# Reordering the first batch's adapter products (z and bu) and their evacuation across the tensor, scalar and vector queues

A Trainium2 kernel in raw Bass, reviewed for correctness before it was run.

## The reference

~~~python
import numpy as np
import jax
import jax.numpy as jnp
def _softmax(x, axis=-1):
    return jax.nn.softmax(x, axis=axis)
def _gelu(x):
    return jax.nn.gelu(x, approximate=True)
def _silu(x):
    return jax.nn.silu(x)
def _sigmoid(x):
    return jax.nn.sigmoid(x)
def _layernorm(x, axis=-1, eps=1e-05):
    m = jnp.mean(x, axis=axis, keepdims=True)
    v = jnp.var(x, axis=axis, keepdims=True)
    return (x - m) / jnp.sqrt(v + eps)
def _scatter_add(tgt, idx, src, axis=0):
    return tgt.at[idx].add(src)
def _segment_sum(src, seg, n):
    return jax.ops.segment_sum(src, seg, n)
kernel_name = 'mk_adaln_ffn_d2_seqx_r4_f29fa9'
def setup_inputs(seed: int=0):
    np.random.seed(seed)
    _w = jnp.asarray
    def _rec_inputs():
        import jax
        import jax.numpy as jnp
        _rk = jax.random.key(seed)
        x = -7.109e-05 + 0.9999 * jax.random.normal(jax.random.fold_in(_rk, 1), (8, 256, 1024), jnp.float32)
        _lenS = 256 - jax.random.randint(jax.random.fold_in(_rk, 7), (8,), 0, max(1, 256 // 4) + 1, jnp.int32)
        _lenS2 = 256 - jax.random.randint(jax.random.fold_in(_rk, 8), (8,), 0, max(1, 256 // 4) + 1, jnp.int32)
        condB_thresholds = jax.random.uniform(jax.random.fold_in(_rk, 11), (8,), jnp.float32, 0.0, 1.82799)
        condB_deltas = jax.random.uniform(jax.random.fold_in(_rk, 12), (8,), jnp.float32, 0.0, 0.0232459)
        condB_zeropoints = jax.random.uniform(jax.random.fold_in(_rk, 13), (8,), jnp.float32, 0.0, 243)
        itok_B_0_2 = jax.random.randint(jax.random.fold_in(_rk, 14), (8,), 0, 3, jnp.int32)
        return (x, condB_thresholds, condB_deltas, condB_zeropoints, itok_B_0_2)
    x, condB_thresholds, condB_deltas, condB_zeropoints, itok_B_0_2 = _rec_inputs()
    def _L0_cond_setup():
        import jax, jax.numpy as jnp
        import numpy as np
        N_LEVELS = 64
        key = jax.random.key(seed)
        k1, k2, k3, k4 = jax.random.split(key, 4)
        x = jax.random.normal(k1, (4, 1024, 1024), dtype=jnp.float32)
        G = 4
        thresholds = jnp.sort(jax.random.uniform(k2, (G,), minval=0.2, maxval=3.0))[::-1].astype(jnp.float32)
        deltas = (jax.random.uniform(k3, (G,)) * 0.02 + 0.005).astype(jnp.float32)
        zero_points = jnp.round(jax.random.uniform(k4, (G,)) * (N_LEVELS - 1)).astype(jnp.float32)
        return {'x': x, 'thresholds': thresholds, 'deltas': deltas, 'zero_points': zero_points}
    _L0_cond_all = _L0_cond_setup()
    _L0_cond_in = {k: v for k, v in _L0_cond_all.items() if k in ()}
    del _L0_cond_all
    def _L0_ffn_setup():
        import jax, jax.numpy as jnp
        import numpy as np
        LORA_SCALE = 16.0 / jnp.sqrt(16.0)
        TOP_K = 2
        key = jax.random.key(seed)
        k1, k2, k3, k4 = jax.random.split(key, 4)
        B_, S, D, O, E, R = (4, 512, 1024, 1024, 4, 16)
        x = jax.random.normal(k1, (B_, S, D), dtype=jnp.float32)
        router_w = jax.random.normal(k2, (E, D), dtype=jnp.float32) * 0.02
        A = jax.random.normal(k3, (E, R, D), dtype=jnp.float32) * 0.02
        B = jax.random.normal(k4, (O,), dtype=jnp.float32)
        B = jax.random.normal(k4, (E, O, R), dtype=jnp.float32) * 0.02
        return {'x': x, 'router_w': router_w, 'A': A, 'B': B}
    _L0_ffn_all = _L0_ffn_setup()
    _L0_ffn_in = {k: v for k, v in _L0_ffn_all.items() if k in ('router_w', 'A', 'B')}
    del _L0_ffn_all
    def _L1_cond_setup():
        import jax, jax.numpy as jnp
        import numpy as np
        B, S, D_IN, D_OUT = (4, 512, 1024, 1024)
        R, NUM_LABELERS = (32, 5)
        LORA_SCALING = 16 / 32
        key = jax.random.key(seed)
        k1, k2, k3, k4, k5 = jax.random.split(key, 5)
        x = jax.random.normal(k1, (B, S, D_IN), dtype=jnp.float32)
        labeler_index = jax.random.randint(k2, (B,), 0, NUM_LABELERS, dtype=jnp.int64)
        W = jax.random.normal(k3, (D_OUT, D_IN), dtype=jnp.float32) * 0.02
        lora_A = jax.random.normal(k4, (NUM_LABELERS, D_IN, R), dtype=jnp.float32) * 0.02
        lora_B_w = jax.random.normal(k5, (D_OUT, R), dtype=jnp.float32) * 0.02
        return {'x': x, 'labeler_index': labeler_index, 'W': W, 'lora_A': lora_A, 'lora_B_w': lora_B_w}
    _L1_cond_all = _L1_cond_setup()
    _L1_cond_in = {k: v for k, v in _L1_cond_all.items() if k in ('W', 'lora_A', 'lora_B_w')}
    del _L1_cond_all
    def _L1_ffn_setup():
        import jax, jax.numpy as jnp
        import numpy as np
        B, T, D_IN, D_OUT = (8, 512, 1024, 1024)
        N_LORAS, RANK = (16, 32)
        SCALING = 1.0
        key = jax.random.key(seed)
        ks = jax.random.split(key, 8)
        std = 1.0 / D_IN ** 0.5
        x = jax.random.normal(ks[0], (B, T, D_IN), dtype=jnp.float32)
        idx = jax.random.randint(ks[1], (B,), 0, N_LORAS)
        gate = jax.nn.one_hot(idx, N_LORAS, dtype=jnp.float32)
        kernel = jax.random.normal(ks[2], (D_IN, D_OUT), dtype=jnp.float32) * std
        bias = jnp.zeros((D_OUT,), dtype=jnp.float32)
        lora_A = jax.random.normal(ks[3], (N_LORAS, RANK, D_IN), dtype=jnp.float32) * std
        lora_B = jax.random.normal(ks[4], (N_LORAS, D_OUT, RANK), dtype=jnp.float32) * 0.01
        lora_A_shared = jax.random.normal(ks[5], (RANK, D_IN), dtype=jnp.float32) * std
        lora_B_shared = jax.random.normal(ks[6], (D_OUT, RANK), dtype=jnp.float32) * 0.01
        return {'x': x, 'gate': gate, 'kernel': kernel, 'bias': bias, 'lora_A': lora_A, 'lora_B': lora_B, 'lora_A_shared': lora_A_shared, 'lora_B_shared': lora_B_shared}
    _L1_ffn_all = _L1_ffn_setup()
    _L1_ffn_in = {k: v for k, v in _L1_ffn_all.items() if k in ('gate', 'kernel', 'bias', 'lora_A', 'lora_B', 'lora_A_shared', 'lora_B_shared')}
    del _L1_ffn_all
    return {'x': x, 'condB_thresholds': condB_thresholds, 'condB_deltas': condB_deltas, 'condB_zeropoints': condB_zeropoints, 'itok_B_0_2': itok_B_0_2, 'L0_ffn_router_w': _L0_ffn_in['router_w'], 'L0_ffn_A': _L0_ffn_in['A'], 'L0_ffn_B': _L0_ffn_in['B'], 'L1_cond_W': _L1_cond_in['W'], 'L1_cond_lora_A': _L1_cond_in['lora_A'], 'L1_cond_lora_B_w': _L1_cond_in['lora_B_w'], 'L1_ffn_gate': _L1_ffn_in['gate'], 'L1_ffn_kernel': _L1_ffn_in['kernel'], 'L1_ffn_bias': _L1_ffn_in['bias'], 'L1_ffn_lora_A': _L1_ffn_in['lora_A'], 'L1_ffn_lora_B': _L1_ffn_in['lora_B'], 'L1_ffn_lora_A_shared': _L1_ffn_in['lora_A_shared'], 'L1_ffn_lora_B_shared': _L1_ffn_in['lora_B_shared']}
def reference(x, condB_thresholds, condB_deltas, condB_zeropoints, itok_B_0_2, L0_ffn_router_w, L0_ffn_A, L0_ffn_B, L1_cond_W, L1_cond_lora_A, L1_cond_lora_B_w, L1_ffn_gate, L1_ffn_kernel, L1_ffn_bias, L1_ffn_lora_A, L1_ffn_lora_B, L1_ffn_lora_A_shared, L1_ffn_lora_B_shared):
    import jax
    import jax.numpy as jnp
    def _L0_cond_ref(x, thresholds, deltas, zero_points):
        import jax, jax.numpy as jnp
        import numpy as np
        N_LEVELS = 64
        G = thresholds.shape[0]
        gi = jnp.sum(jnp.abs(x)[..., None] <= thresholds, axis=-1)
        idx = jnp.minimum(gi, G - 1)
        d = deltas[idx]
        zp = zero_points[idx]
        x_quant = jnp.clip(jnp.round(x / d) + zp, 0, N_LEVELS - 1)
        x_dequant = (x_quant - zp) * d
        return jnp.where(gi == G, jnp.float32(0), x_dequant)
    def _L0_ffn_ref(x, router_w, A, B):
        import jax, jax.numpy as jnp
        import numpy as np
        LORA_SCALE = 16.0 / jnp.sqrt(16.0)
        TOP_K = 2
        D = x.shape[-1]
        flat = x.reshape(-1, D)
        logits = flat @ router_w.T
        topk_vals, topk_idx = jax.lax.top_k(logits, TOP_K)
        sparse = jnp.full_like(logits, -jnp.inf)
        rows = jnp.arange(logits.shape[0])[:, None]
        sparse = sparse.at[rows, topk_idx].set(topk_vals)
        gates = jax.nn.softmax(sparse, axis=-1)
        mid = jnp.einsum('tf,erf->ter', flat, A)
        all_deltas = jnp.einsum('ter,eor->teo', mid, B) * LORA_SCALE
        delta = jnp.einsum('te,teo->to', gates, all_deltas)
        return delta.reshape(*x.shape[:-1], -1)
    def _L1_cond_ref(x, labeler_index, W, lora_A, lora_B_w):
        import jax, jax.numpy as jnp
        import numpy as np
        B, S, D_IN, D_OUT = (4, 512, 1024, 1024)
        R, NUM_LABELERS = (32, 5)
        LORA_SCALING = 16 / 32
        base = jnp.einsum('bsi,oi->bso', x, W)
        labelers_A = lora_A[labeler_index]
        low = jnp.einsum('bsi,bir->bsr', x, labelers_A)
        delta = jnp.einsum('bsr,or->bso', low, lora_B_w) * LORA_SCALING
        return base + delta
    def _L1_ffn_ref(x, gate, kernel, bias, lora_A, lora_B, lora_A_shared, lora_B_shared):
        import jax, jax.numpy as jnp
        import numpy as np
        B, T, D_IN, D_OUT = (8, 512, 1024, 1024)
        N_LORAS, RANK = (16, 32)
        SCALING = 1.0
        base_out = jnp.matmul(x, kernel) + bias
        b = gate.shape[0]
        x_flat = x.reshape(b, -1, x.shape[-1])
        A_eff = jnp.einsum('bn,nri->bri', gate, lora_A)
        B_eff = jnp.einsum('bn,nor->bor', gate, lora_B)
        Ax = jnp.einsum('bri,bti->btr', A_eff, x_flat)
        delta_flat = jnp.einsum('bor,btr->bto', B_eff, Ax)
        Ax_s = jnp.einsum('ri,bti->btr', lora_A_shared, x_flat)
        delta_flat = delta_flat + jnp.einsum('or,btr->bto', lora_B_shared, Ax_s)
        delta = delta_flat.reshape(x.shape[:-1] + (kernel.shape[-1],))
        return base_out + (SCALING * delta).astype(base_out.dtype)
    x = x + _L0_ffn_ref(_L0_cond_ref(x, condB_thresholds, condB_deltas, condB_zeropoints), L0_ffn_router_w, L0_ffn_A, L0_ffn_B)
    x = x + _L1_ffn_ref(_L1_cond_ref(x, itok_B_0_2, L1_cond_W, L1_cond_lora_A, L1_cond_lora_B_w), L1_ffn_gate, L1_ffn_kernel, L1_ffn_bias, L1_ffn_lora_A, L1_ffn_lora_B, L1_ffn_lora_A_shared, L1_ffn_lora_B_shared)
    return x
_drawn_inputs = setup_inputs
def setup_inputs(seed=0):
    import zlib
    import numpy as np
    out = dict(_drawn_inputs(seed))
    spreads = {'L1_ffn_bias': (0.0, 0.1)}
    factors = {'L1_cond_lora_A': 2.748,
     'L1_cond_lora_B_w': 2.745,
     'L1_ffn_lora_A': 2.753,
     'L1_ffn_lora_B': 2.755,
     'L1_ffn_lora_A_shared': 2.772,
     'L1_ffn_lora_B_shared': 2.782}
    for name, (base, spread) in spreads.items():
        noise = np.random.default_rng([zlib.crc32(name.encode()), seed]).standard_normal(out[name].shape)
        drawn = base * np.exp(spread * noise) if base else spread * noise
        out[name] = jnp.asarray(drawn.astype(out[name].dtype))
    for name, factor in factors.items():
        out[name] = (out[name] * factor).astype(out[name].dtype)
    return out
~~~

## The kernel before

This version passed the check below.

Parts that the change does not touch are left out, as marked.

~~~python
import numpy as np
import concourse.bass as bass
from concourse import mybir
F32 = mybir.dt.float32
F32R = mybir.dt.float32r
I16 = mybir.dt.int16
I32 = mybir.dt.int32
U8 = mybir.dt.uint8
ALU = mybir.AluOpType
ACT = mybir.ActivationFunctionType
AX = mybir.AxisListType.X
P = 128
BATCH = 8
TOK = 256
TT = TOK // P
D = 1024
KT = D // P
G = 8
E, R0 = 4, 16
ER = E * R0
RT = ER + E
R = 32
NL = 16
RG = P // NL
NG = R // RG
LAB = 5
HALF = D // 2
HALVES = 2
STEPS = HALVES * KT
BG = P // R
LEVELS = 63.0
TOP_K = 2.0
ZSLOTS = 4
KPARTS = 4
WARM, WARMUPS = 256, 7
LORA0 = 4.0
LORA1 = 0.5
def build(nc, a, out_t, itok):
# ... lines 39 to 119 left out
    t_dram = nc.dram_tensor("t_dram", (R, BATCH, D), F32).ap()
    u_dram = nc.dram_tensor("u_dram", (BATCH, P, KT, R), F32).ap()
    bank = [nc.alloc_psum_tensor(f"bank{i}", [P, HALF], F32)[:] for i in range(8)]
# ... lines 123 to 156 left out
    t_made = sem("t_made")
    kfull, k_sum, kp_hi_made, kp_lo_made = sem("kfull"), sem("k_sum"), sem("kp_hi_made"), sem("kp_lo_made")
    w_hi_made, w_lo_made = sem("w_hi_made"), sem("w_lo_made")
    ufull, u_made = sem("ufull"), sem("u_made")
    ofull, p_hi_made, ofree = sem("ofull"), sem("p_hi_made"), sem("ofree")
    abs_made, levels_made, raised = sem("abs_made"), sem("levels_made"), sem("raised")
    valued, begun, masked, merged = sem("valued"), sem("begun"), sem("masked"), sem("merged")
    mid_made, gate_step, gap_made, exp_made = sem("mid_made"), sem("gate_step"), sem("gap_made"), sem("exp_made")
    gates_made = sem("gates_made")
    mg_made, mgt_full, mgt_made = sem("mg_made"), sem("mgt_full"), sem("mgt_made")
    x_hi_made, x_lo_made, x_neg_made, x_lo_in = (sem(n) for n in ("x_hi_made", "x_lo_made", "x_neg_made", "x_lo_in"))
    x_hi_in = [sem("x_hi_in0"), sem("x_hi_in1")]
    bet_hi_made, bet_lo_made, bpfull, bp_made = sem("bet_hi_made"), sem("bet_lo_made"), sem("bpfull"), sem("bp_made")
    bp_lo_made, bp_copied = sem("bp_lo_made"), sem("bp_copied")
    mg_zeroed = sem("mg_zeroed")
    bufull, bu_made, bu_step, bu_summed = sem("bufull"), sem("bu_made"), sem("bu_step"), sem("bu_summed")
    zfull, zt_made = sem("zfull"), sem("zt_made")
    ub_hi_made, ub_lo_made, z_copied, eye_made = sem("ub_hi_made"), sem("ub_lo_made"), sem("z_copied"), sem("eye_made")
    XPARTS = 2
    XK = KT // XPARTS
    RING = len(obank)
    CRING = len(cols)
    TILES = TT * HALVES
    OWN = BATCH * TILES - HALVES
    ZADD = 1
    AHEAD, HOLD = 2, 1
    LAGS = [(3, 4, 6, 7, 9, 10), (3, 4, 5, 5, 5, 6), (2, 4, 4, 6, 7, 8), (2, 3, 3, 4, 4, 6), (2, 4, 5, 6, 7, 8), (2, 3, 4, 5, 6, 8), (1, 2, 2, 4, 5, 6), (2, 2, 2, 2, 4, 5)]
    TAKEN = [0, 1, 1, 2, 2, 2, 1, 1, 0, 1, 1, 1, 1, 1, 1, 1, 1, 2]
    ORDER = [(c, g) for c in range(BATCH) for g in range(G)]
    SLOTS = STEPS + BATCH * KT
    LAST = STEPS + BATCH * KT - 8
    rest, room = len(ORDER) - AHEAD - sum(TAKEN), LAST + 1 - len(TAKEN)
    TAKEN += [(i + 1) * rest // room - i * rest // room for i in range(room)]
    TAKEN += [0] * (SLOTS - len(TAKEN))
    starts = [AHEAD + sum(TAKEN[:i]) for i in range(SLOTS + 1)]
    GROUPS = [ORDER[starts[i]:starts[i + 1]] for i in range(SLOTS)] + [[]]
    DONE = [max([-1] + [i for i in range(SLOTS) if (c, G - 1) in GROUPS[i]]) for c in range(BATCH)]
    MID, RANK, EXP, GATE, TURN, OUT = {}, {}, {}, {}, {}, {}
    for c, d in enumerate(DONE):
        mid_at, rank_at, exp_at, gate_at, turn_at, out_at = LAGS[c]
        MID[d + mid_at], RANK[d + rank_at], EXP[d + exp_at], GATE[d + gate_at], TURN[d + turn_at] = c, c, c, c, c
        OUT[d + out_at if c < ZSLOTS else max(d + out_at, STEPS + (c - ZSLOTS + 1) * KT)] = c
    OUT = {c: at for at, c in OUT.items()}
    OUT_AT = OUT
    OUT = {at: c for c, at in OUT_AT.items()}
    XAT, UHAT, ULAT, BUAT, ZAT, ZLAT = (0, 1), 2, 3, 4, 5, 7
    V_AT = (4, 10)
    AB_PARTS = [(0, slice(0, D)), (1, slice(0, HALF)), (1, slice(HALF, D))]
    LOADS = STEPS - 2
    TLAG = 3
    def step_of(m):
        return m if m < KT else m + 2
    def load_of(n):
        return n if n < KT else 2 * KT - 1 - n if n < KT + 2 else n - 2
    def tile_of(n):
        return n if n < KT else STEPS - 1 - n
    def side(n):
        return n % 2 if n < KT else (n + 1) % 2
    def former(m):
        return {KT: KT - 1, KT + 1: KT - 2}.get(m, m - 2)
    ZEND = [max(b * KT, OUT_AT[b] - STEPS, 3) for b in range(BATCH)]
    CLOSE = [max(b * KT + 1, ZEND[b] + HOLD) for b in range(BATCH)]
    LAG = 3
    TAKE = [max(2 * q + 1, CLOSE[q // TILES]) + LAG for q in range(BATCH * TILES)]
    READ = [0, 0] + [DONE[c - 2] + 2 for c in range(2, BATCH)]
    STORE = [TAKE[(i + 1) * HALVES - 1] + 1 for i in range(BATCH * TT - 1)]
    FILLS = (2, 3)
    def slot(b, j):
        return STEPS + b * KT + j
    HOMES = [[0, 1, 2, 3]]
    for c in range(1, BATCH):
        first, second, third, fourth = HOMES[-1]
        HOMES.append([third, fourth, second, first])
    def acc(c):
        return HOMES[c][0]
    def turn(c, g):
        return HOMES[c][0 if g == 0 else 1 + (g - 1) % 3]
    def group(g):
        return slice(G - 1 - g, G - g)
    x_v, w_v, k_v = a["xt"], a["w"], a["k"]
    KO = KT // KPARTS
    with nc.allow_non_contiguous_dma(reason="rows of 1 KB and small constants"), nc.Block() as block:
        @block.gpsimd
        def _(pool):
            def quant_input(c):
                if c == 1:
                    pool.wait_ge(w_in[0], 16 * 2)
                if c >= 2:
                    pool.wait_ge(levels_made, (c - 1) * G)
                    pool.wait_ge(abs_made, c - 1)
                pool.dma_start(xq[:, c % 2], x_v[c]).then_inc(xq_in[c % 2], 16)
            def fill(b):
                rows = a["bias"][0:1].to_broadcast([TT * P, D])
                pool.dma_start(out_t[b].rearrange("t p d -> (t p) d"), rows).then_inc(filled, 16)
            def add_tile(b, t):
                pool.wait_ge(filled, 16 * BATCH)
                pool.wait_ge(taken, b * TILES + (t + 1) * HALVES)
                pool.dma_start(out_t[b, t], ost[:, t], accum_op=ALU.add).then_inc(out_stored[t], 16)
            def x_round(c):
                if c == 1:
                    pool.wait_ge(ofull, STEPS)
                elif c == 2:
                    pool.wait_ge(x_lo_made, XPARTS)
                else:
                    pool.wait_ge(x_done, c - 2)
                pool.dma_start(x_hi[c % 3], x_v[c]).then_inc(x_hi_in[c % 2], 16)
            def x_rest(c, p):
                part = slice(p * XK, (p + 1) * XK)
                pool.wait_ge(x_neg_made, (c - 1) * XPARTS + p + 1)
                pool.dma_start(x_lo[:, c % 2, part], x_v[c][:, part], accum_op=ALU.add).then_inc(x_lo_in, 16)
            for c in range(1, BATCH):
                if READ[c] < STEPS:
                    quant_input(c)
                if c in FILLS:
                    for b in range(BATCH):
                        if FILLS.index(c) == b * len(FILLS) // BATCH:
                            fill(b)
            for q in range(BATCH * KT + LAG + 1):
                if q == 0:
                    x_round(1)
                if q % KT == 0 and q // KT + 2 < BATCH:
# ... lines 278 to 371 left out
        def _(act):
# ... lines 373 to 396 left out
            def quant(c, g):
                if g + 1 < G:
                    levels(c, g + 1)
                elif c + 1 < BATCH:
                    levels(c + 1, 0)
                raise_levels(c, g)
                if c and g == 0:
                    magnitude(c)
            def weight_hi(m):
                n = step_of(m)
                act.wait_ge(w_in[side(n)], 16 * (m // 2 + 1))
                if n >= 2:
                    act.wait_ge(ofull, n - 1)
                nc.scalar.activation(w_hi[side(n)], wst[side(n)], ACT.Copy).then_inc(w_hi_made, 1)
            def kp_split(h):
                for o in range(KT):
                    act.wait_ge(k_sum, h * KT + o + 1)
                    if h == 1 and o < KT - 1:
                        act.wait_ge(kp_read, o + 1)
                    elif h == 1:
                        act.wait_ge(ofull, KT)
                    if h == 1:
                        act.wait_ge(vfull, 1)
                    nc.scalar.activation(kp_hi[:, o], kst[:, o], ACT.Copy).then_inc(kp_hi_made, 1)
            def v_lo_rows(h):
                act.wait_ge(vfull, h + 1)
                for g in range(2):
                    act.wait_ge(t_stored[g], 16)
                nc.scalar.activation(tb[R:2 * R, 0, h * HALF:(h + 1) * HALF], vbank[h][0:R], ACT.Copy, scale=LORA1).then_inc(v_lo_made, 1)
            def v_copy():
                act.wait_ge(v_made, HALVES)
                nc.scalar.activation(tb[R:2 * R, 1], tb[R:2 * R, 0], ACT.Copy).then_inc(v_copied, 1)
            def bwp_hi():
                act.wait_ge(bw_in, 16)
                nc.scalar.activation(bwp_k[:, :, R:2 * R], bw[:, :, 0:R], ACT.Copy).then_inc(bwp_hi_made, 1)
            def gate_exp(c):
                act.wait_ge(gap_made, c + 1)
                nc.scalar.activation(expo, gap, ACT.Exp).then_inc(exp_made, 1)
            def gated_out(c):
                act.wait_ge(mgt_full, c + 1)
                if c >= ZSLOTS:
                    act.wait_ge(ofull, STEPS + (c - ZSLOTS + 1) * TILES)
                nc.scalar.activation(zt[2 * R:P, c % ZSLOTS], mgbank[ER:2 * ER, 0:TOK], ACT.Copy).then_inc(mgt_made, 1)
            def x_part(p):
                act.wait_ge(xs_in, 16)
                act.wait_ge(ofull, STEPS)
                part = slice(p * XK, (p + 1) * XK)
                nc.scalar.activation(x_hi[0][:, part], xs[:, part], ACT.Copy).then_inc(x_hi_made, 1)
            def x_neg(c, p):
                act.wait_ge(x_hi_in[c % 2], 16 * ((c + 1) // 2))
                if c == 1:
                    act.wait_ge(ofull, STEPS)
                else:
                    act.wait_ge(x_done, c - 1)
                part = slice(p * XK, (p + 1) * XK)
                nc.scalar.activation(x_lo[:, c % 2, part], x_hi[c % 3][:, part].bitcast(F32), ACT.Copy, scale=-1.0).then_inc(x_neg_made, 1)
            def ub_hi(c):
                act.wait_ge(ub_in[c % 2], 32 * (c // 2 + 1))
                if c:
                    act.wait_ge(z_read, c)
                else:
                    act.wait_ge(vfull, HALVES)
                nc.scalar.activation(ubp[:, :, 0], ub[:, c % 2], ACT.Copy).then_inc(ub_hi_made, 1)
            def z_copy(c):
                act.wait_ge(z_read, c + 1)
                if c >= ZSLOTS:
                    act.wait_ge(ofull, STEPS + (c - ZSLOTS + 1) * TILES)
                nc.scalar.activation(zt[0:2 * R, c % ZSLOTS], zbank[2 * R:P, 0:TOK], ACT.Copy).then_inc(z_copied, 1)
                if c:
                    act.wait_ge(zt_made, c)
                else:
                    act.wait_ge(bias_made, 1)
                nc.scalar.activation(zs, zbank[0:2 * R, 0:TOK], ACT.Copy).then_inc(z_copied, 1)
            def eyes():
                act.wait_ge(ident_made, 1)
                for i in range(2):
                    last = nc.scalar.activation(bu[0:2 * R, i], ident[0:2 * R, 0:2 * R].bitcast(F32), ACT.Copy)
                last.then_inc(eye_made, 1)
            def bu_out(c):
                act.wait_ge(bufull, c + 1)
                if c >= 2:
                    act.wait_ge(zfull, c - 1)
                nc.scalar.activation(bu[2 * R:P, c % 2], zsum[0:ER, TOK:TOK + 2 * R], ACT.Copy).then_inc(bu_made, 1)
            def bp_lo_out():
                for h in range(HALVES):
                    act.wait_ge(bpfull, h + 1)
                    for g in range(2, NG):
                        act.wait_ge(t_stored[g], 16)
                    nc.scalar.activation(tb[2 * R:P, 0, h * HALF:(h + 1) * HALF], sbank[h][0:ER], ACT.Copy).then_inc(bp_lo_made, 1)
            def bp_copy():
                act.wait_ge(bp_made, HALVES)
                nc.scalar.activation(tb[2 * R:P, 1], tb[2 * R:P, 0], ACT.Copy).then_inc(bp_copied, 1)
            def bias_hi():
                act.wait_ge(bias_in, 16)
                nc.scalar.activation(bias, bias_raw, ACT.Copy).then_inc(bias_hi_made, 1)
            def out_tile(n):
                c, (t, h) = n // TILES, divmod(n % TILES, HALVES)
                act.wait_ge(ofull, STEPS + n + 1)
                if c:
                    act.wait_ge(out_stored[t], 16 * c)
                nc.scalar.activation(ost[:, t, h * HALF:(h + 1) * HALF], cols[n % CRING], ACT.Copy).then_inc(taken, 1)
            def rows_out(n):
                g, h = divmod(n, HALVES)
                act.wait_ge(tfull, n + 1)
                at = g // 2 * 2 * R
                nc.scalar.activation(tst[at:at + 2 * R, g % 2, h * HALF:(h + 1) * HALF], tbank[g % 2][h * 2 * R:(h + 1) * 2 * R],
                                     ACT.Copy).then_inc(t_made, 1)
            for m in range(KT // 4):
                act.wait_ge(afull, m + 1)
                for i in range(2):
                    last = nc.scalar.activation(
                        aefft[:, 2 * m + i].rearrange("p (b g r) -> p b g r", b=BATCH, g=NG),
                        obank[m][:, i * BATCH * R:(i + 1) * BATCH * R].rearrange("p (g r b) -> p b g r", g=NG, b=BATCH), ACT.Copy)
                last.then_inc(afree, 1)
            act.wait_ge(ab_in, 16)
            for part in AB_PARTS:
                nc.scalar.activation(ab[(slice(None),) + part], ab_raw[(slice(None),) + part], ACT.Copy).then_inc(ab_hi_made, 1)
            weight_hi(0)
            kp_split(0)
            bwp_hi()
            act.wait_ge(ident_in, 16)
# ... lines 518 to 530 left out
            act.wait_ge(bwp_made, 1)
            weight_hi(1)
            u_out(0)
            p_out(0)
            for i in range(HALVES):
                rows_out(i)
            magnitude(0)
            levels(0, 1)
            u_out(1)
            raise_levels(0, 1)
            weight_hi(2)
            levels(0, 2)
            for n in range(STEPS):
                if n > 1 and n + 1 < STEPS and n + 1 not in (KT, KT + 1):
                    weight_hi(load_of(n + 1))
                if n == KT:
                    u_out(n - 1)
                if n > 1:
                    p_out(n - 1)
                if 1 < n <= NG:
                    for i in range(HALVES):
                        rows_out((n - 1) * HALVES + i)
                if n == KT - 1:
                    kp_split(1)
                if n - 1 in V_AT:
                    v_lo_rows(V_AT.index(n - 1))
                if n - 3 == V_AT[1]:
                    v_copy()
                if n == STEPS - 1:
                    act.wait_ge(ofull, STEPS - 1)
                    act.wait_ge(bet_in, 16)
                    nc.scalar.activation(betp[:, :, ER:2 * ER], bet[:, :, ER:2 * ER], ACT.Copy).then_inc(bet_hi_made, 1)
                if n in OUT:
                    gated_out(OUT[n])
                if n == STEPS - 2:
                    bias_hi()
                if n == 0:
                    for c, g in GROUPS[0]:
                        quant(c, g)
                if 1 < n < KT - 1:
                    u_out(n)
                for c, g in GROUPS[n + 1]:
                    quant(c, g)
                if n in EXP:
                    gate_exp(EXP[n])
            p_out(STEPS - 1)
            for p in range(XPARTS):
                x_part(p)
            ub_hi(0)
            for c, g in GROUPS[STEPS + 1]:
                quant(c, g)
            bp_lo_out()
            eyes()
            for q in range(BATCH * KT + LAG + 1):
                b, j = divmod(q, KT)
                if q == 2:
                    z_copy(0)
                if b + 1 < BATCH and j == ZLAT:
                    z_copy(b + 1)
                if q == 2:
                    bu_out(0)
                    bp_copy()
                for n in range(BATCH * TILES):
                    if TAKE[n] == q:
                        out_tile(n)
                if slot(b, j) in OUT:
                    gated_out(OUT[slot(b, j)])
                if 0 < q < BATCH * KT:
                    for c, g in GROUPS[slot(b, j) + 1]:
                        quant(c, g)
                if slot(b, j) in EXP:
                    gate_exp(EXP[slot(b, j)])
                if b + 1 < BATCH and j in XAT:
                    x_neg(b + 1, XAT.index(j))
                if b + 1 < BATCH and j == UHAT:
                    ub_hi(b + 1)
                if b + 1 < BATCH and j == BUAT:
                    bu_out(b + 1)
            for n in range(BATCH * TILES):
                if TAKE[n] > BATCH * KT + LAG:
                    out_tile(n)
        @block.vector
        def _(dve):
            def value(c, g):
                dve.wait_ge(raised, c * G + g + 1)
                v = val[:, turn(c, g)]
                nc.vector.tensor_scalar(v, v, width[:, group(g)], unshift[:, group(g)], ALU.min, ALU.add).then_inc(valued, 1)
            def mask(c, g):
                if g == 1:
                    if c:
                        dve.wait_ge(merged, c * (G - 1))
                elif g >= 3:
                    dve.wait_ge(merged, c * (G - 1) + g - 2)
                nc.vector.tensor_scalar(inside[:, g % 2], absx, thr[:, group(g)], None, ALU.is_gt).then_inc(masked, 1)
            def merge(c, g):
                dve.wait_ge(valued, c * G + g + 1)
                dve.wait_ge(masked, c * (G - 1) + g)
                if g == 1:
                    dve.wait_ge(begun, c + 1)
                else:
                    dve.wait_ge(merged, c * (G - 1) + g - 1)
                nc.vector.copy_predicated(val[:, acc(c)], inside[:, g % 2], val[:, turn(c, g)]).then_inc(merged, 1)
            def begin(c):
                dve.wait_ge(valued, c * G + 1)
                dve.wait_ge(abs_made, c + 1)
                nc.vector.scalar_tensor_tensor(val[:, acc(c)], absx, thr[:, group(0)], val[:, acc(c)],
                                               ALU.is_gt, ALU.mult).then_inc(begun, 1)
            def quant(c, g):
                value(c, g)
                if g == 0:
                    begin(c)
                if g + 1 < G:
                    mask(c, g + 1)
                if g:
                    merge(c, g)
            def weight_lo(m):
                n = step_of(m)
                dve.wait_ge(w_hi_made, m + 1)
                if n >= 2:
                    dve.wait_ge(ofull, n - 1)
                nc.vector.tensor_tensor(w_lo[side(n)], wst[side(n)], w_hi[side(n)].bitcast(F32), ALU.subtract).then_inc(w_lo_made, 1)
            def v_add(h):
# ... lines 653 to 675 left out
            dve.wait_ge(small_in, 16)
            nc.vector.max(thr, par[:, 0])
            nc.vector.reciprocal(inv, par[:, 1])
            nc.vector.tensor_scalar(width, par[:, 1], LEVELS, None, ALU.mult)
# ... lines 680 to 685 left out
            GATE_STEPS = 10
# ... lines 687 to 753 left out
            ab_lo(2)
            dve.wait_ge(bwp_hi_made, 1)
            nc.vector.tensor_tensor(bwp_k[:, :, 0:R], bw[:, :, 0:R], bwp_k[:, :, R:2 * R].bitcast(F32), ALU.subtract).then_inc(bwp_made, 1)
            value(0, 0)
            weight_lo(1)
            begin(0)
            mask(0, 1)
            quant(0, 1)
            def ranks(k):
                if k in RANK:
                    order(RANK[k])
                if k in GATE:
                    gate(GATE[k])
            def p_out(n):
                dve.wait_ge(p_hi_made, n + 1)
                h, i = n // KT, tile_of(n)
                if n < KT:
                    dve.wait_ge(tfull, n // HALVES * HALVES + HALVES)
                nc.vector.tensor_tensor(p_lo[:, h, i], obank[n % RING], p_hi[:, h, i].bitcast(F32), ALU.subtract).then_inc(ofree, 1)
            for n in range(STEPS):
                if 1 < n < KT:
                    k_add(1, n - 2)
                if n == KT:
                    k_add(1, KT - 1)
                    kp_lo_part(1)
                if n and n + 1 < STEPS and n + 1 not in (KT, KT + 1):
                    weight_lo(load_of(n + 1))
                if n:
                    p_out(n - 1)
                if n - 1 in V_AT:
                    v_add(V_AT.index(n - 1))
                if n == STEPS - 1:
                    dve.wait_ge(bet_hi_made, 1)
                    nc.vector.tensor_tensor(betp[:, :, 0:ER], bet[:, :, 0:ER], betp[:, :, ER:2 * ER].bitcast(F32), ALU.subtract).then_inc(bet_lo_made, 1)
                if n == KT - 1:
                    k_add(1, n - 1)
                for c, g in GROUPS[n]:
                    quant(c, g)
                ranks(n)
            p_out(STEPS - 1)
            for p in range(XPARTS):
                x_part(p)
            ub_lo(0)
            dve.wait_ge(bias_hi_made, 1)
            nc.vector.tensor_tensor(bias[R:2 * R], bias_raw[R:2 * R], bias[R:2 * R].bitcast(F32),
                                    ALU.subtract).then_inc(bias_made, 1)
            def bu_add(c):
                dve.wait_ge(bu_made, c + 1)
                row = bu[2 * R:P, c % 2]
                nc.vector.tensor_tensor(row, zsum[ER:2 * ER, TOK:TOK + 2 * R], row, ALU.add).then_inc(bu_step, 1)
                dve.wait_ge(bu_step, c + 1)
                nc.vector.tensor_tensor(row, zsum[ER:2 * ER, TOK + 2 * R:TOK + 4 * R], row, ALU.add).then_inc(bu_summed, 1)
            def z_sum(c):
                dve.wait_ge(zfull, c + 1)
                dve.wait_ge(z_copied, 2 * (c + 1))
                nc.vector.tensor_tensor(zt[0:2 * R, c % ZSLOTS], zsum[0:2 * R, 0:TOK], zs, ALU.add).then_inc(zt_made, 1)
            for b in range(BATCH):
                for j in range(KT):
                    if b * KT + j - ZADD in ZEND:
                        z_sum(ZEND.index(b * KT + j - ZADD))
                    if b == 0 and j == 2:
                        bu_add(0)
                    if b + 1 < BATCH and j == BUAT + 1:
                        bu_add(b + 1)
                    ranks(slot(b, j))
                    for c, g in GROUPS[slot(b, j)]:
                        quant(c, g)
                    if b == 0 and j == 0:
                        for h in range(HALVES):
                            bp_add(h)
                    if b + 1 < BATCH and j == ULAT:
                        ub_lo(b + 1)
        @block.tensor
        def _(pe):
            mm = nc.tensor.matmul
            gm = gmix.rearrange("p r b -> p (r b)")
            def keep_warm(n):
                for _ in range(n):
                    mm(obank[3][:, 0:WARM], warm[:, 0:P], warm, start=True, stop=True)
            pe.wait_ge(warm_made, 1)
            keep_warm(WARMUPS)
            pe.wait_ge(gmix_made, 1)
            def k_update(h, o):
                if h == 0 and o >= len(kfirst):
                    pe.wait_ge(k_sum, o - len(kfirst) + 2)
                elif h and o == 0:
                    pe.wait_ge(ab_lo_made, len(AB_PARTS))
                    pe.wait_ge(k_sum, KT)
                elif h and o == KT - 1:
                    pe.wait_ge(k_sum, KT + o - 1)
                elif h and o < KT - 2:
                    pe.wait_ge(k_sum, KT + o)
                elif h:
                    pe.wait_ge(t_made, HALVES * NG)
                mm(kbank[h][o], ab[:, 0, o * P:(o + 1) * P], ab[:, 1, h * HALF:(h + 1) * HALF],
                   start=True, stop=True).then_inc(kfull, 1)
            def v_product(h):
                pe.wait_ge(bwp_padded, 1)
                pe.wait_ge(t_made, NG * HALVES)
                pe.wait_ge(bwp_made, 1)
                pe.wait_ge(kp_lo_made, (h + 1) * KT)
                for o in range(KT):
                    mm(vbank[h][0:3 * R], bwp[:, 2 * R * o:2 * R * o + 3 * R], kp_hi[:, o], start=o == 0, stop=False)
                    last = mm(vbank[h][0:3 * R], bwp[:, 2 * R * o:2 * R * o + 3 * R], kp_lo[:, o], start=False, stop=o == KT - 1)
                last.then_inc(vfull, 1)
            for g in range(NG):
                pe.wait_ge(lora_in[g], 16)
                for o in range(KT):
                    at = o % 2 * BATCH * R + g * BATCH * RG
                    last = mm(obank[o // 2][:, at:at + BATCH * RG], la[:, g, o * P:(o + 1) * P], gm, start=True, stop=True)
                    if g == NG - 1 and o % 2:
                        last.then_inc(afull, 1)
            pe.wait_ge(bw_in, 16)
            for o in range(KT):
                if o < KT // 2:
                    pe.wait_ge(afree, o // 2 + 1)
                else:
                    pe.wait_ge(afree_late, o // 2 - KT // 4 + 1)
                last = mm(cbank[:, 0:BATCH * R], bw[:, o], aefft[:, o], start=o == 0, stop=o == KT - 1)
            last.then_inc(cfull, 1)
            def u_product(n):
# ... lines 875 to 919 left out
            def bu_begin(c):
# ... lines 921 to 926 left out
                for k in range(KT):
                    last = mm(zsum[:, TOK:TOK + 4 * R], betp[:, k], ubp[:, k].rearrange("p h c -> p (h c)"), start=k == 0, stop=k == KT - 1)
                last.then_inc(bufull, 1)
            def z_begin(c):
                t = c % 2
                if c:
# ... lines 933 to 1000 left out
                            k_update(1, n)
                    last.then_inc(ofull, 1)
                if n == 0:
                    u_adapters(0)
                if n < NG:
                    for i in range(HALVES):
                        table_product(n * HALVES + i)
                if n == KT - 1:
                    u_product(n)
                    u_adapters(n)
                if 0 < n < KT - 1:
                    k_update(1, n - 1)
                if n in V_AT:
                    v_product(V_AT.index(n))
                if n in MID and h:
                    mid(MID[n])
                if n in TURN:
                    gated_turn(TURN[n])
            pe.wait_ge(bet_lo_made, 1)
            pe.wait_ge(k_sum, HALVES * KT)
            for h in range(HALVES):
                for o in range(KT):
                    k = tile_of(h * KT + o)
                    pe.wait_ge(ofree, h * KT + o + 1)
                    mm(sbank[h], betp[:, k], p_hi[:, h, k], start=o == 0, stop=False)
                    last = mm(sbank[h], betp[:, k], p_lo[:, h, k], start=False, stop=o == KT - 1)
                last.then_inc(bpfull, 1)
            def close(n):
                c, (t, h) = n // TILES, divmod(n % TILES, HALVES)
                mm(cols[n % CRING], zt[:, c % ZSLOTS, t * P:(t + 1) * P], tb[:, c % 2, h * HALF:(h + 1) * HALF],
                   start=False, stop=True).then_inc(ofull, 1)
            for q in range(BATCH * KT):
                b, j = divmod(q, KT)
                n, part = divmod(q, 2)
                s, (t, h) = b % 2, divmod(n % TILES, HALVES)
                if q == 0:
                    pe.wait_ge(x_lo_made, XPARTS)
                elif j == 0:
                    pe.wait_ge(x_hi_in[b % 2], 16 * ((b + 1) // 2))
                    pe.wait_ge(x_lo_in, 16 * b * XPARTS)
                if part == 0:
                    if n < RING:
                        pe.wait_ge(ofree, STEPS)
                    elif n < CRING:
                        pe.wait_ge(bp_made, HALVES)
                    else:
                        pe.wait_ge(taken, n - CRING + 1)
                o, at = cols[n % CRING], slice(t * P, (t + 1) * P)
                if part == 0 and n >= OWN:
                    if n == OWN:
                        pe.wait_ge(ones_made, 1)
                        pe.wait_ge(bias_made, 1)
                    mm(o, ones, bias[:, h * HALF:(h + 1) * HALF], start=True, stop=False)
                for k in range(part * KT // 2, (part + 1) * KT // 2):
                    mm(o, x_hi[b % 3][:, k, at], p_hi[:, h, k], start=k == 0 and n < OWN, stop=False)
                    mm(o, x_hi[b % 3][:, k, at], p_lo[:, h, k], start=False, stop=False)
                    last = mm(o, x_lo[:, s, k, at], p_hi[:, h, k], start=False, stop=False)
                if j == KT - 1:
                    last.then_inc(x_done, 1)
                if q == 1:
                    bu_begin(0)
                    z_begin(0)
                if q in ZEND:
                    z_end(ZEND.index(q))
                if q in CLOSE:
                    c = CLOSE.index(q)
                    pe.wait_ge(zt_made, c + 1)
                    pe.wait_ge(tb_in[c % 2], 16 * (c // 2 + 1))
                    pe.wait_ge(v_made, HALVES)
                    pe.wait_ge(v_copied, 1)
                    pe.wait_ge(bp_made, HALVES)
                    if c:
                        pe.wait_ge(bp_copied, 1)
                    for m in range(c * TILES, min((c + 1) * TILES, (q + 1) // 2)):
                        close(m)
                elif part and q > CLOSE[b]:
                    close(n)
                if slot(b, j) in MID:
                    mid(MID[slot(b, j)])
                if slot(b, j) in TURN:
                    gated_turn(TURN[slot(b, j)])
                if b + 1 < BATCH and j == BUAT:
                    bu_begin(b + 1)
                if b + 1 < BATCH and j == ZAT:
                    z_begin(b + 1)
def kernel(**inputs):
    import concourse.bacc as bacc
    from concourse.bass_utils import run_bass_kernel_spmd
    v = {k: np.asarray(x) for k, x in inputs.items()}
    c = np.ascontiguousarray
    i4, i16 = np.arange(E), np.arange(P)
    before = np.broadcast_to((i4[None, :] < i4[:, None]).astype(np.float32), (P, TT, E, E))
    arrays = {
        "xt": c(v["x"].reshape(BATCH, TOK, KT, P).transpose(0, 3, 2, 1)),
        "small": c(np.concatenate([
            np.broadcast_to(np.concatenate([v["condB_thresholds"], v["condB_deltas"], v["condB_zeropoints"]]), (P, 3 * G)),
            np.tile(v["L1_ffn_gate"].T, (RG, 1)), (i16[:, None] // NL == np.arange(RG)[None, :]).astype(np.float32)], axis=1)),
        "ra": c(np.concatenate([v["L0_ffn_A"].reshape(ER, D), v["L0_ffn_router_w"]]).reshape(RT, KT, P).transpose(2, 1, 0)),
        "bet": c(np.tile(v["L0_ffn_B"].reshape(E, KT, P, R0).transpose(2, 1, 0, 3).reshape(P, KT, ER), (1, 1, 2))),
        "w": c(v["L1_cond_W"].reshape(KT, P, KT, P).transpose(2, 1, 0, 3)),
        "k": c(v["L1_ffn_kernel"].reshape(KT, P, HALVES, HALF).transpose(2, 1, 0, 3)),
        "ab": c(np.tile(np.stack([v["L1_ffn_lora_A_shared"], v["L1_ffn_lora_B_shared"].T], 1), (3, 1, 1))),
        "la": c(v["L1_ffn_lora_A"].transpose(1, 0, 2).reshape(NG, P, D).transpose(1, 0, 2)),
        "lb": c(v["L1_ffn_lora_B"].transpose(2, 0, 1).reshape(NG, P, D).transpose(1, 0, 2)),
        "bw": c(np.tile(v["L1_cond_lora_B_w"].reshape(KT, P, R).transpose(1, 0, 2), (1, 1, BG))),
        "al": c(v["L1_cond_lora_A"].reshape(LAB, KT, P, R).transpose(0, 2, 1, 3)),
        "alt": c(v["L1_cond_lora_A"].transpose(0, 2, 1)),
        "bias": c(np.where((i16 % P == 0)[:, None] | (i16 == R)[:, None], v["L1_ffn_bias"][None, :], np.float32(0))),
        "bdmask": (i16[:, None] // R == i16[None, :] // R).astype(np.float32),
        "ident": np.eye(P, dtype=np.float32),
        "before": c(before),
        "itok": c(v["itok_B_0_2"].reshape(1, BATCH)),
    }
    nc = bacc.Bacc("TRN2", target_bir_lowering=False, num_devices=1, dynamic_dma_scratch_size=4096)
    aps = {k: nc.dram_tensor(f"{k}_in", x.shape, mybir.dt.from_np(x.dtype), kind="ExternalInput").ap() for k, x in arrays.items()}
    out_t = nc.dram_tensor("out_t", (BATCH, TT, P, D), F32, kind="ExternalOutput").ap()
    itok = aps.pop("itok")
    build(nc, aps, out_t, itok)
    r = run_bass_kernel_spmd(nc, [{f"{k}_in": x for k, x in arrays.items()}], core_ids=[0])
    return r.results[0]["out_t"].reshape(BATCH, TOK, D)
~~~

## The change

In the output phase, the first batch's `bu_begin(0)` moves one slot later on the tensor queue, so that `z_begin(0)` and the main products need not queue behind it. Its consumers move with it: `bu_out(0)` goes to q = 3, `bu_add(0)` to j = 4, and the earliest `z_end` from slot 3 to slot 4. Because `z_begin(0)` now precedes `bu_begin(0)`, `ub_hi` gains a wait on `bufull` so that `ubp` is not refilled while the bu product still reads it.

~~~diff
--- before.py
+++ after.py
@@ -213,9 +213,9 @@
     def side(n):
         return n % 2 if n < KT else (n + 1) % 2
     def former(m):
         return {KT: KT - 1, KT + 1: KT - 2}.get(m, m - 2)
-    ZEND = [max(b * KT, OUT_AT[b] - STEPS, 3) for b in range(BATCH)]
+    ZEND = [max(b * KT, OUT_AT[b] - STEPS, 4) for b in range(BATCH)]
     CLOSE = [max(b * KT + 1, ZEND[b] + HOLD) for b in range(BATCH)]
     LAG = 3
     TAKE = [max(2 * q + 1, CLOSE[q // TILES]) + LAG for q in range(BATCH * TILES)]
     READ = [0, 0] + [DONE[c - 2] + 2 for c in range(2, BATCH)]
@@ -453,8 +453,9 @@
             def ub_hi(c):
                 act.wait_ge(ub_in[c % 2], 32 * (c // 2 + 1))
                 if c:
                     act.wait_ge(z_read, c)
+                    act.wait_ge(bufull, c)
                 else:
                     act.wait_ge(vfull, HALVES)
                 nc.scalar.activation(ubp[:, :, 0], ub[:, c % 2], ACT.Copy).then_inc(ub_hi_made, 1)
             def z_copy(c):
@@ -587,10 +588,11 @@
                     z_copy(0)
                 if b + 1 < BATCH and j == ZLAT:
                     z_copy(b + 1)
                 if q == 2:
+                    bp_copy()
+                if q == 3:
                     bu_out(0)
-                    bp_copy()
                 for n in range(BATCH * TILES):
                     if TAKE[n] == q:
                         out_tile(n)
                 if slot(b, j) in OUT:
@@ -810,9 +812,9 @@
             for b in range(BATCH):
                 for j in range(KT):
                     if b * KT + j - ZADD in ZEND:
                         z_sum(ZEND.index(b * KT + j - ZADD))
-                    if b == 0 and j == 2:
+                    if b == 0 and j == 4:
                         bu_add(0)
                     if b + 1 < BATCH and j == BUAT + 1:
                         bu_add(b + 1)
                     ranks(slot(b, j))
@@ -1057,10 +1059,11 @@
                     last = mm(o, x_lo[:, s, k, at], p_hi[:, h, k], start=False, stop=False)
                 if j == KT - 1:
                     last.then_inc(x_done, 1)
                 if q == 1:
+                    z_begin(0)
+                if q == 2:
                     bu_begin(0)
-                    z_begin(0)
                 if q in ZEND:
                     z_end(ZEND.index(q))
                 if q in CLOSE:
                     c = CLOSE.index(q)
~~~

## The check

The check is the build for the chip, then a run in the instruction-level simulator with its race detector on. The run must end, and the outputs must be finite and agree with the reference within bounds. The ways it can end:

A. it passes
B. a data race: two accesses to the same memory (SBUF, PSUM or DRAM) that nothing orders, a PSUM bank conflict among them
C. a semaphore race: a wait that different increments can meet, or an increment or clear that is not ordered with a wait and can change what the wait sees
D. deadlock or hang: instructions wait on each other for ever, whether the build finds the cycle, the simulator stops, or the run times out
E. NaN or inf turns up in an output or on the way
F. wrong values: finite, but they differ from the reference by more than the check allows
G. a read of memory that was never written or still holds another tile's data, or an access out of bounds
H. the build refuses the kernel: no space, an operand or instruction that the hardware rules do not allow, or a check of the builder such as low-precision accumulation
I. the chip stops the program with an error

## The review, before the run

**Schedule worked out.** From `TAKEN`, DONE = [4, 12, 20, 31, 41, 52, 62, 72]. OUT_AT − STEPS = [−2, 2, 12, 21, 33, 44, 52, 61].
- ZEND goes from [3, 8, 16, 24, 33, 44, 52, 61] to [4, 8, …]; only entry 0 moves and the entries stay distinct, so `ZEND.index` is safe.
- CLOSE[0] goes from 4 to 5.
- TAKE[0..3] goes from 7, 7, 8, 10 to 8, 8, 8, 10.
- STORE[0] goes from 8 to 9, still distinct from 11 and 15.

**`ubp` reuse.** Both products of batch 0 read `ubp`, and `ub_hi(1)` overwrites half 0 at ACT q = 2. `z_read` used to imply that bu was done; it no longer does. The added `act.wait_ge(bufull, c)` restores that for c = 1 and is redundant for c ≥ 2, where bu at j = 4 still precedes z at j = 5. `ub_lo(1)` at DVE j = 3 now runs before `bu_add(0)`. It subtracts the half that `ub_hi(1)` writes, so it should follow `ub_hi_made` 2 and hence both products.

**The `zsum` bank.** The order is bu_begin(0) at q = 2, bu_out(0) (`bufull` 1), bu_add(0) (`bu_made` 1), then z_end(0) at q = 4, which needs the summed `bu`. z_sum(0) follows at DVE j = 5, and bu_begin(1) at PE q = 4 follows z_end(0).

Previously close(0) at q = 4 waited for `zt_made` 1 before bu_begin(1). Now the close is at q = 5, so that accidental cover is gone. The passing version already ran z_end(5) and bu_begin(6) at q = 44 with CLOSE[5] = 45, and z_end(6) with bu_begin(7) at q = 52 with CLOSE[6] = 53. `bu_begin` must therefore guard the bank itself. A start clears written-bits across the bank, as the Trainium skill's PSUM page states, but the groups here are serial.

**Deadlock trace.**
- ACT q = 2: z_copy(0) needs PE q = 1. gated_out(1) needs the turn at slot 17, PE q = 1. ub_hi(1) needs PE q = 2.
- ACT q = 3: bu_out(0) needs PE q = 2.
- DVE j = 3: ub_lo(1) needs ACT q = 2.
- DVE j = 4: bu_add(0) needs ACT q = 3.
- PE q = 4: z_end(0) needs DVE j = 4. bu_begin(1) then needs z_sum(0) at DVE j = 5, which needs only `zfull` 1 and `z_copied` 2.
- ACT q = 4: bu_out(1) runs last, after the quant work that DVE may need. DVE j = 5 runs z_sum(0) before bu_add(1).

No MID or TURN falls in slots 18 to 20, so there is no cycle.

**Closes and the output ring.** At q = 5, `range(0, min(4, 3))` closes tiles 0, 1 and 2; q = 7 closes tile 3. Each tile is closed once and in order, so the `ofull` counts match `out_tile`. Taking tiles 0 and 1 one slot later still precedes any ring reuse. Pool's add at q = 9 waits for `taken` 2 from ACT q = 8, which depends on PE q = 5.

**`zbank`.** z_copy(0) reads it after `z_read` 1. z_begin(1) at q = 5 follows long after z_copy(0). bu_begin(0) now overlaps z_copy(0), which matters only if `zbank` and `zsum` share a bank. Their column ranges and separate names make that unlikely.

**Numerics, shapes, build.** No operand, dtype or access pattern changes, and the z and bu sums do not depend on their order.

**Least trust.** `z_begin(0)` now runs before `bu_begin(0)`, and the waits of both bodies are left out of the listing. If only `bu_begin` waits for `ub_hi_made` and `ub_lo_made`, z_begin(0) would race with ub_lo(0). The x operands are covered by `x_lo_made` at q = 0, and that wait also orders earlier `vbank` reads, but it does not cover `ub_lo(0)`, which follows `x_part` on DVE. The other visible helpers mostly state their own preconditions, even redundantly (`v_product`, the close block). The new `bufull` wait shows that the lost implication was considered.

Chances: A 0.79, B 0.10, C 0.02, D 0.04, E 0.01, F 0.02, G 0.01, H 0.005, I 0.005.

Forecast: A.

## The result

The version passed the check.

## An earlier try

An earlier version of this change failed with a data race:

~~~text
RaceCondition: Single-core race (core 0)
WRITE(ubp_112) without proper synchronization with prior op READ(ubp_112) which is PE instruction #696, but this WRITE is only synchronized with PE instructions through #683.
Prior Instruction I-3147 :  PE Matmult wait:S[bp_made]>=2 out=[dt.float32@bank5_set+256:[[512, 128], [1, 128]]] in=[dt.float32r@ubp_112_set:[[1024, 128], [1, 128]], dt.float32r@betp_116_set:[[1024, 128], [1, 128]]] start_tensor_calc=True stop_tensor_calc=False tile_size=(128, 128) tile_position=(0, 0) 
Current Instruction I-860 : ACT Activation wait:S[z_read]>=1 out=[dt.float32r@ubp_112_set:[[1024, 128], [128, 8], [1, 64]]] in=[dt.float32@ub_62_set+512:[[1024, 128], [1, 512]], 0, 1, 0] func=ActivationFunctionType.Copy  update:S[ub_hi_made]++1
~~~

From that version to this one:

~~~diff
--- before.py
+++ after.py
@@ -448,18 +448,19 @@
                     act.wait_ge(ofull, STEPS)
                 else:
                     act.wait_ge(x_done, c - 1)
                 part = slice(p * XK, (p + 1) * XK)
                 nc.scalar.activation(x_lo[:, c % 2, part], x_hi[c % 3][:, part].bitcast(F32), ACT.Copy, scale=-1.0).then_inc(x_neg_made, 1)
             def ub_hi(c):
                 act.wait_ge(ub_in[c % 2], 32 * (c // 2 + 1))
                 if c:
                     act.wait_ge(z_read, c)
+                    act.wait_ge(bufull, c)
                 else:
                     act.wait_ge(vfull, HALVES)
                 nc.scalar.activation(ubp[:, :, 0], ub[:, c % 2], ACT.Copy).then_inc(ub_hi_made, 1)
             def z_copy(c):
                 act.wait_ge(z_read, c + 1)
                 if c >= ZSLOTS:
                     act.wait_ge(ofull, STEPS + (c - ZSLOTS + 1) * TILES)
                 nc.scalar.activation(zt[0:2 * R, c % ZSLOTS], zbank[2 * R:P, 0:TOK], ACT.Copy).then_inc(z_copied, 1)
                 if c:
~~~

## Which parts matter

Each of these was run through the same check:

- the change without its part at lines 217 to 217 (from `ZEND = [max(b * KT, OUT_AT[b] - STEPS, 3) for b in range(BATCH)]`) of the kernel before: deadlocked ("DeadlockException: Deadlock detected! / simulate(): machine quiescent with 7 timeline(s) still parked — deadlock: /   core 0 I-148: parked on SemWait { wait: SyncWait { sync_type: semaphore, id: 119, ant_name: Some("x_done"), wait_mode: sem_ge_imm, wait_value: Some(1), wait_reg: None }, receive_overhead_ns: 8 }")
- the change without its part at lines 457 to 457 (from `else:`) of the kernel before: failed with a data race ("RaceCondition: Single-core race (core 0) / WRITE(ubp_112) without proper synchronization with prior op READ(ubp_112) which is PE instruction #696, but this WRITE is only synchronized with PE instructions through #683. / Prior Instruction I-3147 :  PE Matmult wait:S[bp_made]>=2 out=[dt.float32@bank5_set+256:[[512, 128], [1, 128]]] in=[dt.float32r@ubp_112_set:[[1024, 128], [1, 128]], dt.float32r@betp_116_set:[[1024, 128], [1, 128]]] start_tensor_calc=True stop_tensor_calc=False tile_size=(128, 128) tile_position=(0, 0) ")
- the change without its part at lines 591 to 592 (from `bu_out(0)`) of the kernel before: passed the check

## Why

**`ubp` being refilled.** This is one of the two places that the runs decide. Batch 0's z and bu products both read `ubp`, and ACT overwrites half 0 in `ub_hi(1)`, called at q = 2 (b = 0, j = 2). Before the change, `bu_begin(0)` stood in front of `z_begin(0)` on the tensor queue, so `act.wait_ge(z_read, c)` covered both products. After the swap, `z_begin(0)` is at q = 1 and `bu_begin(0)` at q = 2, and `z_read` says nothing about bu.

The earlier try had no second wait and raced. The run of this change without that part gave the same report. The reader named there is a matmul into `bank5` at offset 256 with `betp` as an operand, which fits `zsum[:, TOK:TOK + 4 * R]` in `bu_begin`. The writer was synchronised through PE #683 and the reader is #696. The twelve numbers between match the main products of q = 2: four values of `k`, three matmuls each.

`act.wait_ge(bufull, c)` closes it. `last.then_inc(bufull, 1)` sits on the last bu matmul, so `bufull` 1 means that every bu read of `ubp` for batch 0 has finished. For c of 2 or more, bu (j = `BUAT` = 4) still precedes z (j = `ZAT` = 5), so there the wait adds no ordering. No cycle arose in the run, and no printed wait of PE's q = 2 needs an ACT call of q = 2.

**`ZEND` and `bu_add` moving together.** `OUT_AT[0] - STEPS` is 4 + 10 − 16 = −2, so `ZEND[0]` is now the literal 4. DVE runs `z_sum(0)` in the slot after `ZEND[0]`, at the head of the trip:
- Now `bu_add(0)` is at j = 4 and `z_sum(0)` at j = 5, in that order.
- With `ZEND[0]` left at 3, `z_sum(0)` falls in j = 4, in front of `bu_add(0)` in the same trip.

In that second layout, PE's code order puts `z_end(0)` at q = 3. DVE's code order puts `z_sum(0)` and then `bu_add(0)`. `z_sum(0)` holds DVE on `zfull`, which by its use `z_end(0)` raises. If `z_end(0)` waits for the summed `bu`, it waits for `bu_add(0)`, which sits behind `z_sum(0)`.

The run without this part did deadlock. The one waiter shown wants `x_done` 1, which PE first raises at q = 7, so PE stopped before that. The body of `z_end` is left out, so the cycle itself is read from the visible calls.

**Placement of `bu_out(0)`.** The run without this part passed, with `bu_out(0)` back at q = 2. Its `act.wait_ge(bufull, c + 1)` orders the read after the bu product in either slot. The move was not needed to pass the check.

**Closes and output tiles.** `CLOSE[0]` is 5. At q = 5, `min(4, 3)` closes tiles 0 to 2, and q = 7 closes tile 3 through the `elif`. `ofull` still rises in tile order, and `out_tile` waits for `STEPS + n + 1`. Reuse of a column is held by `pe.wait_ge(taken, n - CRING + 1)`, whatever slot `TAKE` names.

**Not settled.** `bu_add(0)` back at j = 2 and the swap on the tensor queue undone were not run. Which waits in `z_begin` and `bu_begin` protect the filling of `ubp` and the `zsum` bank cannot be read here, apart from the `bp_made` wait that the race report shows on the bu matmul. The pass shows that they were sufficient in that run.

## On a chip

The Trainium skill's PSUM page says that two engines in one bank and quadrant at once raise an error on the chip, even at disjoint columns. `bu_begin(0)` at q = 2 can now overlap `z_copy(0)`. The report puts the bu output in `bank5`, but nothing shown gives the bank of `zbank`, so that separation rests on the simulator pass alone; no chip run is shown.

## The review in hindsight

The forecast was right. The deciding step was "`z_read` used to imply that bu was done; it no longer does", followed by the reading that the new `bufull` wait restores it. The earlier try and the run without that line show exactly this race. The order of `bu_add(0)` at j = 4 and `z_sum(0)` at j = 5 was also traced, and it is what the deadlocked run lacked, though the review did not say that the old `ZEND` would have reversed it.

One step left unshown is "Taking tiles 0 and 1 one slot later still precedes any ring reuse". `CRING` depends on a list that is not visible, so this was assumed. What orders the reuse is the printed wait on `taken`. The remark that column ranges and separate names make a shared bank for `zbank` and `zsum` unlikely was likewise a guess, and the report's `bank5` settles only one side of it.

## What to carry to other kernels

When two products that read one buffer swap places on an in-order queue, find every wait that used the later one's semaphore to stand for both, and check that each refill is still ordered after both readers. When a producer moves to a later slot, check on each consuming queue that calls in the same slot still run in dependency order: here one table entry left at 3 put `z_sum(0)` ahead of `bu_add(0)`, and that run deadlocked. Moving a call that carries its own wait may change nothing for correctness, as the run with `bu_out(0)` back in its old slot shows.
